# Moving the early units' U1 pieces from the Vector engine to ScalarE staging plus a GpSimd add in the FFN phase

A Trainium2 kernel in raw Bass, reviewed for correctness before it was run.

## The reference

~~~python
import numpy as np
import jax
import jax.numpy as jnp
def _softmax(x, axis=-1):
    return jax.nn.softmax(x, axis=axis)
def _gelu(x):
    return jax.nn.gelu(x, approximate=True)
def _silu(x):
    return jax.nn.silu(x)
def _sigmoid(x):
    return jax.nn.sigmoid(x)
def _layernorm(x, axis=-1, eps=1e-05):
    m = jnp.mean(x, axis=axis, keepdims=True)
    v = jnp.var(x, axis=axis, keepdims=True)
    return (x - m) / jnp.sqrt(v + eps)
def _scatter_add(tgt, idx, src, axis=0):
    return tgt.at[idx].add(src)
def _segment_sum(src, seg, n):
    return jax.ops.segment_sum(src, seg, n)
kernel_name = 'mk_gnn_ffn_d1_gnn_r8_933d51'
def setup_inputs(seed: int=0):
    np.random.seed(seed)
    _w = jnp.asarray
    def _rec_inputs():
        import jax
        import jax.numpy as jnp
        _gk = jax.random.key(seed)
        x = -8.776e-05 + 1 * jax.random.normal(jax.random.fold_in(_gk, 1), (1250, 512), jnp.float32)
        src = jax.random.randint(jax.random.fold_in(_gk, 2), (20000,), 0, 1250, jnp.int32)
        dst = jax.random.randint(jax.random.fold_in(_gk, 3), (20000,), 0, 1250, jnp.int32)
        _o = jnp.argsort(dst, stable=True)
        src = src[_o]
        dst = dst[_o]
        return (x, src, dst)
    x, src, dst = _rec_inputs()
    def _L0_gnn_setup():
        import jax, jax.numpy as jnp
        import numpy as np
        N_NODES = 1250
        N_EDGES = 20000
        D_IN = 512
        D_OUT = 512
        LEAKY_SLOPE = 0.01
        EPS = 1e-12
        key = jax.random.key(seed)
        k1, k2, k3, k4, k5, k6 = jax.random.split(key, 6)
        x = jax.random.normal(k1, (N_NODES, D_IN), dtype=jnp.float32)
        src = jax.random.randint(k2, (N_EDGES,), 0, N_NODES, dtype=jnp.int64)
        dst = jax.random.randint(k3, (N_EDGES,), 0, N_NODES, dtype=jnp.int64)
        scale = 1.0 / np.sqrt(D_IN)
        W_self = jax.random.normal(k4, (D_IN, D_OUT), dtype=jnp.float32) * scale
        W_neigh = jax.random.normal(k5, (D_IN, D_OUT), dtype=jnp.float32) * scale
        b = jax.random.normal(k6, (D_OUT,), dtype=jnp.float32) * scale
        return {'x': x, 'src': src, 'dst': dst, 'W_self': W_self, 'W_neigh': W_neigh, 'b': b}
    _L0_gnn_all = _L0_gnn_setup()
    _L0_gnn_in = {k: v for k, v in _L0_gnn_all.items() if k in ('W_self', 'W_neigh', 'b')}
    del _L0_gnn_all
    def _L0_ffn_setup():
        import jax, jax.numpy as jnp
        import numpy as np
        DIM = 512
        FFN_DIM = 1408
        GROUP = 128
        EPS = 1e-05
        def _quantize_weight(w, group_size):
            o, i = w.shape
            wg = w.reshape(o, i // group_size, group_size)
            scale = jnp.mean(jnp.abs(wg), axis=-1, keepdims=True) + EPS
            wq = jnp.clip(jnp.round(wg / scale), -1.0, 1.0) * scale
            return wq.reshape(o, i)
        def _bitlinear(x, w, group_size=GROUP):
            wq = w + jax.lax.stop_gradient(_quantize_weight(w, group_size) - w)
            return jnp.einsum('bsd,fd->bsf', x, wq)
        key = jax.random.key(seed)
        k_x, k_g, k_u, k_d = jax.random.split(key, 4)
        x = jax.random.normal(k_x, (8, 512, DIM), dtype=jnp.float32)
        sd_in = 1.0 / np.sqrt(DIM)
        sd_ffn = 1.0 / np.sqrt(FFN_DIM)
        w_gate = jax.random.normal(k_g, (FFN_DIM, DIM), dtype=jnp.float32) * sd_in
        w_up = jax.random.normal(k_u, (FFN_DIM, DIM), dtype=jnp.float32) * sd_in
        w_down = jax.random.normal(k_d, (DIM, FFN_DIM), dtype=jnp.float32) * sd_ffn
        return {'x': x, 'w_gate': w_gate, 'w_up': w_up, 'w_down': w_down}
    _L0_ffn_all = _L0_ffn_setup()
    _L0_ffn_in = {k: v for k, v in _L0_ffn_all.items() if k in ('w_gate', 'w_up', 'w_down')}
    del _L0_ffn_all
    return {'x': x, 'src': src, 'dst': dst, 'L0_gnn_W_self': _L0_gnn_in['W_self'], 'L0_gnn_W_neigh': _L0_gnn_in['W_neigh'], 'L0_gnn_b': _L0_gnn_in['b'], 'L0_ffn_w_gate': _L0_ffn_in['w_gate'], 'L0_ffn_w_up': _L0_ffn_in['w_up'], 'L0_ffn_w_down': _L0_ffn_in['w_down']}
def reference(x, src, dst, L0_gnn_W_self, L0_gnn_W_neigh, L0_gnn_b, L0_ffn_w_gate, L0_ffn_w_up, L0_ffn_w_down):
    import jax
    import jax.numpy as jnp
    def _L0_gnn_ref(x, src, dst, W_self, W_neigh, b):
        import jax, jax.numpy as jnp
        import numpy as np
        N_NODES = 1250
        N_EDGES = 20000
        D_IN = 512
        D_OUT = 512
        LEAKY_SLOPE = 0.01
        EPS = 1e-12
        msg_sum = jax.ops.segment_sum(x[src], dst, num_segments=N_NODES)
        deg = jax.ops.segment_sum(jnp.ones((src.shape[0],), x.dtype), dst, num_segments=N_NODES)
        neigh = msg_sum / jnp.maximum(deg, 1.0)[:, None]
        h = x @ W_self + neigh @ W_neigh + b
        h = jnp.where(h >= 0, h, LEAKY_SLOPE * h)
        norm = jnp.sqrt(jnp.sum(h * h, axis=1, keepdims=True))
        return h / jnp.maximum(norm, EPS)
    def _L0_ffn_ref(x, w_gate, w_up, w_down):
        import jax, jax.numpy as jnp
        import numpy as np
        DIM = 512
        FFN_DIM = 1408
        GROUP = 128
        EPS = 1e-05
        def _quantize_weight(w, group_size):
            o, i = w.shape
            wg = w.reshape(o, i // group_size, group_size)
            scale = jnp.mean(jnp.abs(wg), axis=-1, keepdims=True) + EPS
            wq = jnp.clip(jnp.round(wg / scale), -1.0, 1.0) * scale
            return wq.reshape(o, i)
        def _bitlinear(x, w, group_size=GROUP):
            wq = w + jax.lax.stop_gradient(_quantize_weight(w, group_size) - w)
            return jnp.einsum('bsd,fd->bsf', x, wq)
        gate = _bitlinear(x, w_gate)
        up = _bitlinear(x, w_up)
        h = jax.nn.silu(gate) * up
        return _bitlinear(h, w_down)
    x = x + _L0_gnn_ref(_layernorm(x, axis=-1), src, dst, L0_gnn_W_self, L0_gnn_W_neigh, L0_gnn_b)
    x = x + _L0_ffn_ref(_layernorm(x, axis=-1)[None], L0_ffn_w_gate, L0_ffn_w_up, L0_ffn_w_down)[0]
    return x
_drawn_inputs = setup_inputs
def setup_inputs(seed=0):
    import zlib
    import numpy as np
    out = dict(_drawn_inputs(seed))
    spreads = {}
    factors = {'L0_gnn_W_neigh': 5.211, 'L0_gnn_b': 8.0}
    for name, (base, spread) in spreads.items():
        noise = np.random.default_rng([zlib.crc32(name.encode()), seed]).standard_normal(out[name].shape)
        drawn = base * np.exp(spread * noise) if base else spread * noise
        out[name] = jnp.asarray(drawn.astype(out[name].dtype))
    for name, factor in factors.items():
        out[name] = (out[name] * factor).astype(out[name].dtype)
    return out
~~~

## The kernel before

This version passed the check below.

Parts that the change does not touch are left out, as marked.

~~~python
from contextlib import ExitStack
import concourse.bass as bass
from concourse import mybir
F32 = mybir.dt.float32
F32R = mybir.dt.float32r
BF16 = mybir.dt.bfloat16
U16 = mybir.dt.uint16
I32 = mybir.dt.int32
ALU = mybir.AluOpType
ACT = mybir.ActivationFunctionType
P = 128
WIN = 50
ROUND = 12582912.0
LN_EPS = 1e-5
NORM_EPS = 1e-12
Q_EPS = 1e-5
SLOPE = 0.01
def gnn_ffn(nc, x, src, dst, w_self, w_neigh, bias, w_gate, w_up, w_down, out):
    N, D = x.shape
    E = src.shape[0]
    F = w_gate.shape[0]
    TP = 125
    NT = N // TP
    KD = D // P
    NF = F // P
    NC = -(-E // P)
    NCP = 160
    EPD = E // N
    SC = 5
    NB = 1 + NC // SC
    LASTB = N - WIN
    WINS = [(0, 14), (4, 22), (11, 31), (18, 40), (24, 50)]
    WINS_0 = [(0, 14), (4, 30)]
    WINS_N = [(8, 31), (17, 38), (26, 45), (35, 50), (45, 50)]
    HOTW = NT * max(b - a for a, b in WINS)
    assert (N, D, E, F) == (TP * NT, 512, EPD * N, 1408) and NC == 157 == 2 + SC * (NB - 1) and NT * WIN <= 512
    HOT = 7
    RW = 4 * P
    RAWS = 4
    DEG = [(0, 3), (3, 6), (6, NT)]
    DEG_SLOT = [36, 57]
    DEG_BLOCKS = [11, 20]
    CHECK, FLAG = 20, 27
    DEG_COL = 500
    TQ = 126
    CT = [(0, 3), (3, 6), (6, NT)]
    CW = 512
# ... lines 48 to 77 left out
    SB, SBS = 8, 3
    hot_src = place("hot_src", [P, SBS, SB, P], BF16, "tq_d")
    MAGS = 2
# ... lines 81 to 152 left out
    with ExitStack() as ctx:
        bank = [ctx.enter_context(nc.psum_tensor(f"bank{i}", [P, 512], F32)) for i in range(8)]
        def bf(i):
            return bank[i][:, :].bitcast(BF16)
        def sem(name):
            return ctx.enter_context(nc.semaphore(name))
        const_done = sem("const_done")
        edges_in = sem("edges_in")
        LN_GROUPS = [(0, 1), (1, 2), (2, 4), (4, NT)]
# ... lines 162 to 195 left out
        SLOTS = 8 * NT
        FIRST = 6
# ... lines 198 to 223 left out
        JOBS = len(job_load)
        load_end = [sum(n for _, n in loads[:l + 1]) for l in range(len(loads))]
        assert JOBS == 3 * NF * KD
        def tq_of(j):
# ... lines 228 to 243 left out
        GB, GC = 50, 32
        GK, GQ = N // GB, NCP // GC
# ... lines 246 to 249 left out
        gen_taken = sem("gen_taken")
        deg_rows = sem("deg_rows")
        deg_row_out = sem("deg_row_out")
        deg_ready = sem("deg_ready")
        rdeg_done = sem("rdeg_done")
        n_ready = sem("n_ready")
        hsum = sem("hsum")
        leaky = sem("leaky")
        squares = sem("squares")
        norms = sem("norms")
        inv_done = sem("inv_done")
        x1_done = sem("x1_done")
        stats1 = sem("stats1")
        root1 = sem("root1")
        rstd1 = sem("rstd1")
        normed1 = sem("normed1")
        x1n_T = sem("x1n_T")
        def x1_bank(t):
            return bank[t % 2 if t < 7 else 7]
        xhi_done = sem("xhi_done")
        xlo_done = sem("xlo_done")
        NL = len(loads) - LOADS1
        def down_jobs(n):
            lo, hi = (LOADS1 + max(0, min(NL, 3 * i // 2)) for i in (n, n + 1))
            return range(load_end[lo - 1], load_end[hi - 1])
        UNITS = [(0, 0), (0, 1), (1, 0), (1, 1), (0, 2), (1, 2)]
        UNITS += [(f, c) for f in range(2, NF - 3) for c in range(3)] + [(f, c) for c in (2, 0, 1) for f in range(NF - 3, NF)]
        NU = len(UNITS)
        assert NU == 3 * NF and CT[2][1] * TQ <= CW + CT[2][0] * TQ
        unit = {fc: u for u, fc in enumerate(UNITS)}
        first_of = [min(unit[f, c] for c in range(3)) for f in range(NF)]
        last_of = [max(unit[f, c] for c in range(3)) for f in range(NF)]
        LAG = 3
        TURN = ["G0", "U0", "D1", "G1", "U1", "D2", "G2", "U2", "D3", "G3", "U3", "D0"]
        def by_act(u, what):
            if what == "O":
                return u in (6, 8, 0, 1)
            return what in ("G0", "U0") or what in ("D1", "D3")[:2 if u < NU - 1 else 0]
        def width(u):
            a, b = CT[UNITS[u][1]]
            return (b - a) * TQ
        def before(u):
            f, c = UNITS[u]
            return unit.get((f - 1, c))
        turn_of = {}
        pieces = []
        FINAL = [unit[NF - 1, c] for c in (2, 0, 1)]
        for n in range(NU + LAG):
            for what in TURN:
                u = n - LAG if what[0] == "D" else n
                if 0 <= u < NU:
                    pieces.append((u, what))
                    turn_of[u, what] = n
            for u in FINAL:
                if n == {FINAL[0]: FINAL[0] + LAG + 1, FINAL[1]: NU + LAG - 2, FINAL[2]: NU + LAG - 1}[u]:
                    for t in range(*CT[UNITS[u][1]]):
                        pieces.append((t, "O"))
                        turn_of[t, "O"] = n
        index = {p: i for i, p in enumerate(pieces)}
        RING = [2, 6, 1, 0, 4, 3, 5]
        added = {}
        for p in pieces:
            if by_act(*p) and (p[1] == "O" or p[1][0] == "D" and UNITS[p[0]][0]):
                added[p] = len(added) + 1
        out_of = {t: v for v in FINAL for t in range(*CT[UNITS[v][1]])}
        stage = {}
        slot_before = {}
        for p in added:
            o = {"D1": 0, "D3": 1}[p[1]] if p[1] != "O" else len([q for q in stage if q[1] == "O"]) % 2
            same = [q for q in stage if stage[q][0] == o]
            stage[p] = (o, len(same) % 2)
            if len(same) >= 2:
                slot_before[p] = same[-2]
        took = {}
        for i, p in enumerate(pieces):
            took[p] = 1 + sum(by_act(*q) == by_act(*p) for q in pieces[:i])
        BANK7 = {(0, "U3"): ("X", 7), (1, "U1"): ("T", 1, 0), (1, "U3"): ("X", 8), (2, "U1"): ("T", 0, 1), (2, "U3"): ("X", 9),
                 (3, "U3"): ("T", 1, 1), (4, "U3"): ("T", 2, 0), (6, "U3"): ("T", 3, 0), (7, "U3"): ("T", 2, 1),
                 (8, "U3"): ("T", 3, 1)}
        for f in range(3, NF - 3):
            BANK7[first_of[f], "U3"] = ("T", f + 1, 0)
            if f < NF - 4:
                BANK7[last_of[f], "U3"] = ("T", f + 1, 1)
        for v, what in ((NU - 11, ("T", NF - 1, 0)), (NU - 10, ("T", NF - 2, 0)), (NU - 9, ("T", NF - 3, 1)),
                        (NU - 8, ("T", NF - 1, 1)), (NU - 7, ("T", NF - 2, 1))):
            BANK7[v, "U3"] = what
        t_slot = [f % 2 for f in range(NF - 1)] + [2]
        through7 = [("T", 0, 0)] + [BANK7[e] for e in sorted(BANK7)]
        turn_T = {e: i for i, e in enumerate(e for e in through7 if e[0] == "T")}
        piece_ready = sem("piece_ready")
        act_took = sem("act_took")
        dve_took = sem("dve_took")
        silu_done = sem("silu_done")
        h_done = sem("h_done")
        hhi_done = sem("hhi_done")
        hlo_done = sem("hlo_done")
        d_added = sem("d_added")
        t_ready = sem("t_ready")
        t_done = sem("t_done")
        def sg_of(u):
            return (sg[:, u % 2, :] if u < NU - 1 else bank[7])[:, 0:width(u)]
        def hh_of(u):
            return (hh[:, u % 2, :] if u < NU - 1 else bank[7])[:, 0:width(u)]
        def took_sem(u, what):
            return act_took if by_act(u, what) else dve_took
        def bank_of(u, what):
            return bank[RING[index[u, what] % len(RING)]]
        def nodes_of(u):
            a, b = CT[UNITS[u][1]]
            return slice(a * TQ, b * TQ)
        def job_of(u, what):
            f, k = UNITS[u][0], int(what[1])
            return {"G": KD * f + k, "U": KD * (NF + f) + k, "D": 2 * KD * NF + down_order.index((k, f))}[what[0]]
        def general_dve(dve, any_outside):
            with dve.If(any_outside):
# ... lines 365 to 367 left out
                with dve.Fori(0, GK) as k:
                    with dve.Fori(0, GQ) as q:
# ... lines 370 to 377 left out
                        nc.vector.scalar_tensor_tensor(out=key[:, 0:GC], in0=src_hi[:, cs], scalar=float(GB),
                                                       in1=tmp[:, 0:GC], op0=ALU.mult, op1=ALU.add)
                        dve.drain()
                        nc.vector.scalar_tensor_tensor(out=tmp[:, 0:GC], in0=key[:, 0:GC], scalar=1.0, in1=win0[:, 0:GC],
                                                       op0=ALU.add, op1=ALU.mult)
                        dve.drain()
                        nc.vector.tensor_scalar(key[:, 0:GC], tmp[:, 0:GC], 1.0, None, ALU.subtract)
# ... lines 385 to 438 left out
        def _(sp):
# ... lines 440 to 462 left out
            for t, what in pieces:
                if what == "O":
                    if by_act(t, what):
                        sp.wait_ge(d_added, added[t, what])
                    else:
                        sp.wait_ge(dve_took, took[t, what])
                    sp.dma_start(out[t * TP:t * TP + 112, :], x_sb[0:112, t, :]).then_inc(out_done, 16)
                    if out_of[t] != NU - 1:
                        sp.dma_start(out[t * TP + 112:(t + 1) * TP, :], x_sb[112:TP, t, :]).then_inc(out_done, 16)
            sp.wait_ge(out_done, 32 * NT)
        @block.gpsimd
        def _(pool):
            nc.gpsimd.memset(e_i[:], -1).then_inc(const_done, 1)
            nc.gpsimd.memset(ident[:], 1.0).then_inc(const_done, 1)
            nc.gpsimd.memset(ident_b[:], 1.0).then_inc(const_done, 1)
            pool.wait_ge(const_done, 3)
            for m in (ident, ident_b):
                nc.gpsimd.affine_select(out=m[:], in_=m[:], compare_op=ALU.is_equal, fill=0.0, base=0,
                                        pattern=[[-1, P]], channel_multiplier=1).then_inc(const_done, 1)
            nc.gpsimd.memset(win0[:], 0.0).then_inc(const_done, 1)
            nc.gpsimd.iota(iota[:], pattern=[[1, 512]], base=0, channel_multiplier=0,
                           allow_small_or_imprecise_dtypes=True).then_inc(const_done, 1)
            nc.gpsimd.iota(blk0[:], pattern=[[GB, GK]], base=0, channel_multiplier=0,
                           allow_small_or_imprecise_dtypes=True).then_inc(const_done, 1)
            nc.gpsimd.memset(ones[:], 1.0).then_inc(const_done, 1)
            nc.gpsimd.memset(eps[:], LN_EPS).then_inc(const_done, 1)
            nc.gpsimd.memset(xn[:], 0.0).then_inc(const_done, 1)
            for j, (lo, hi) in enumerate(WINS):
                nc.gpsimd.iota(iota_w[j][:], pattern=[[WIN, NT], [1, hi - lo]], base=lo, channel_multiplier=0,
                               allow_small_or_imprecise_dtypes=True).then_inc(rows_set, 1)
            nc.gpsimd.memset(a_t[:, :, LASTB:N].bitcast(F32), 0.0).then_inc(zeroed, 1)
            nc.gpsimd.memset(base_f[:, 0:1], 0.0).then_inc(zeroed, 1)
            nc.gpsimd.memset(base_f[:, NB - 1:NB], float(LASTB)).then_inc(zeroed, 1)
            for k, wins in ((0, WINS_0), (NB - 1, WINS_N)):
                for j, (lo, hi) in enumerate(wins):
                    c = first_chunk[k] + j
                    nc.gpsimd.memset(win_lo[:, c:c + 1], float(lo)).then_inc(rows_set, 1)
                    nc.gpsimd.memset(win_hi[:, c:c + 1], float(hi - 1)).then_inc(rows_set, 1)
            for j, (lo, hi) in enumerate(WINS):
                cs = slice(first_chunk[1] + j, first_chunk[NB - 1], SC)
                nc.gpsimd.memset(win_lo[:, cs], float(lo)).then_inc(rows_set, 1)
                nc.gpsimd.memset(win_hi[:, cs], float(hi - 1)).then_inc(rows_set, 1)
            nc.gpsimd.memset(gap_w[:], WIN - 1.0).then_inc(rows_set, 1)
            nc.gpsimd.memset(least[:], 0.0).then_inc(rows_set, 1)
            pool.wait_ge(rows_set, SC + 2 * (len(WINS_0) + len(WINS_N) + SC) + 2)
            nc.gpsimd.memset(gap_w[:, 0:1], WINS_0[-1][1] - 1.0).then_inc(rows_set, 1)
            for c, k in enumerate(DEG_BLOCKS):
                nc.gpsimd.memset(least[:, k - 1:k], DEG[c][1] * TP + 1.0).then_inc(rows_set, 1)
            def scales_of(l):
                js = slice(load_end[l] - loads[l][1], load_end[l])
                pool.wait_ge(abs_done, load_end[l])
                nc.gpsimd.tensor_scalar(thr[:, js], absum[:, js], 0.5 / P, 0.5 * Q_EPS, ALU.mult, ALU.add).then_inc(scales, 1)
            for l in range(LOADS1):
                scales_of(l)
            pool.wait_ge(bias_in, 16)
            pool.wait_ge(joined, NB - 1)
            for t in range(NT):
                pool.wait_ge(z_out, t + 1)
                nc.gpsimd.tensor_tensor(z[:, t, :], z[:, t, :], bias_b[0:TP, :], ALU.add).then_inc(z_done, 1)
            for l in range(LOADS1, len(loads)):
                scales_of(l)
            nc.gpsimd.tensor_scalar(nscale[:], absum[:], 1.0 / P, Q_EPS, ALU.mult, ALU.add).then_inc(nscales, 1)
            def add_down(u, what):
                p = (u, what)
                o, slot = stage[p]
                pool.wait_ge(act_took, took[p])
                if (before(u), what) in added:
                    pool.wait_ge(d_added, added[before(u), what])
                to = acc[:, int(what[1]), nodes_of(u)]
                nc.gpsimd.tensor_tensor(to, to, d_one[:, o, slot, 0:width(u)], ALU.add).then_inc(d_added, 1)
            for n in range(NU + LAG):
                if 1 <= n < NU:
                    u = n - 1
                    w = width(u)
                    pool.wait_ge(silu_done, u + 1)
                    pool.wait_ge(dve_took, took[u, "U3"])
                    if u >= 2:
                        pool.wait_ge(hlo_done, u - 1)
                    nc.gpsimd.tensor_tensor(hh[:, u % 2, 0:w], sg[:, u % 2, 0:w], u_acc[:, u % 2, 0:w], ALU.mult).then_inc(h_done, 1)
                if (n - LAG, "D1") in added:
                    add_down(n - LAG, "D1")
                if 1 <= n < NU:
                    u = n - 1
                    w = width(u)
                    pool.wait_ge(hhi_done, u + 1)
                    if u >= h_slots:
                        pool.wait_ge(piece_ready, index[u - h_slots, "D0"] + 1)
                    nc.gpsimd.tensor_tensor(h_lo[:, u % h_slots, 0:w], hh[:, u % 2, 0:w], h_hi[:, u % h_slots, 0:w].bitcast(F32),
                                            ALU.subtract).then_inc(hlo_done, 1)
                if (n - LAG, "D3") in added:
                    add_down(n - LAG, "D3")
                for p in added:
                    if p[1] == "O" and turn_of[p] == n:
                        o, slot = stage[p]
                        pool.wait_ge(act_took, took[p])
                        nc.gpsimd.tensor_tensor(x_sb[:, p[0], :], x_sb[:, p[0], :], d_one[0:TP, o, slot, 0:D],
                                                ALU.add).then_inc(d_added, 1)
        @block.scalar
        def _(act):
            def layernorm_root(g, ready, var, sdev, done):
                a, b = g
                act.wait_ge(ready, b)
                nc.scalar.activation(sdev[0:TP, a:b], var[0:TP, a:b, 1], ACT.Sqrt, bias=eps[0:TP, :]).then_inc(done, 1)
            def spread_src(b):
                if b >= SBS:
# ... lines 568 to 574 left out
            def abs_of(j):
                l, i = job_load[j]
                act.wait_ge(raw_in[l % RAWS], 16 * (l // RAWS + 1))
                if i == 0 and l >= MAGS:
                    act.wait_ge(ternary, load_end[l - MAGS])
                if j == JOBS1:
# ... lines 581 to 587 left out
            for slot in range(SLOTS + 8):
# ... lines 589 to 591 left out
                if slot == FIRST + 1:
                    act.wait_ge(prep, 9)
                    _, bases = nc.values_load_multi_w_load_instructions(
                        base_i[0:1, :], engines=[act.engine], min_val=0, max_val=LASTB,
                        skip_runtime_bounds_check_because="base_f is clamped to 0..LASTB on the chip")
                for b in batches_in(slot):
                    spread_src(b)
# ... lines 599 to 606 left out
                if slot == 11:
                    layernorm_root(LN_GROUPS[3], stats, mv, sd, root)
                if i == 6 and t < NT:
                    act.wait_ge(y_ready, t + 1)
                    nc.scalar.activation(y_hi[:, t, :], bank[4 + t % 2][0:TP, :], ACT.Copy).then_inc(yhi_done, 1)
                if i == 2 and 1 <= t <= NT:
                    act.wait_ge(z_ready, t)
                    nc.scalar.activation(z[:, t - 1, :], bank[6][0:TP, :], ACT.Copy).then_inc(z_out, 1)
                if i == 5 and t + 1 < NT:
                    act.wait_ge(xn_T, t + 2)
                    nc.scalar.activation(xnT[:, t + 1, 0:KD * TP], bank[3][:, 0:KD * TP], ACT.Copy).then_inc(xnT_done, 1)
                if slot < SLOTS:
                    for j in jobs_in(slot, 6):
                        abs_of(j)
                    for k in blocks_ending(slot):
# ... lines 622 to 624 left out
                        if k == 0:
                            act.wait_ge(zeroed, 3)
                            to, cols = a_t[:, :, 0:WINS_0[-1][1]], slice(0, WINS_0[-1][1])
                        else:
                            act.wait_ge(block_out, k)
                            to, cols = a_t[:, :, 1:N][:, :, bass.ds(bases[k], WIN - 1)], slice(1, WIN)
                        nc.scalar.activation(to, bank[k % 3][0:TP, 0:NT * WIN].rearrange("p (s d) -> p s d", d=WIN)[:, :, cols],
                                             ACT.Copy).then_inc(block_out, 1)
                    if slot - 1 in DEG_SLOT:
# ... lines 634 to 658 left out
            for n in range(NT):
# ... lines 660 to 664 left out
                    act.wait_ge(squares, n)
                nc.scalar.activation(bank[3][0:TP, :], z[:, n, :], ACT.Square, accum_out=ss[0:TP, n:n + 1]).then_inc(squares, 1)
                act.wait_ge(squares, n + 1)
                nc.scalar.activation(nrm[0:TP, n:n + 1], ss[0:TP, n:n + 1], ACT.Sqrt).then_inc(norms, 1)
                if n >= 1:
                    root_of(n - 1)
                if n == NT - 1:
                    normalize1(n - 2)
                    x1_high(n - 3)
                else:
                    if n >= 3:
                        x1_high(n - 3)
                    if n >= 2:
                        normalize1(n - 2)
                if n == 0:
                    degree_out(2)
                for j in down_jobs(n):
                    abs_of(j)
            def take(u, what, to):
                if took[u, what] == 1:
                    act.wait_ge(nscales, 1)
                act.wait_ge(piece_ready, index[u, what] + 1)
                j = job_of(u, what)
                nc.scalar.activation(to, bank_of(u, what)[:, 0:width(u)], ACT.Copy, scale=nscale[:, j:j + 1]).then_inc(act_took, 1)
            for n in range(NU + LAG):
                if n < NU:
                    w = width(n)
                    if n >= 2:
                        act.wait_ge(silu_done, n - 1)
                    take(n, "G0", g_acc[:, n % 2, 0:w])
                    if n >= 2:
                        act.wait_ge(h_done, n - 1)
                    take(n, "U0", u_acc[:, n % 2, 0:w])
                if n == 0:
                    normalize1(NT - 2)
                    x1_high(7)
                if n == 1:
                    root_of(NT - 1)
                if n == 2:
                    normalize1(NT - 1)
                if 1 <= n <= NU:
                    u = n - 1
                    wu = width(u)
                    act.wait_ge(dve_took, took[u, "G3"])
                    nc.scalar.activation(sg_of(u), g_acc[:, u % 2, 0:wu], ACT.Silu).then_inc(silu_done, 1)
                for what in ("D1", "D2", "D3"):
                    v = n - LAG
                    if 0 <= v and by_act(v, what):
                        o = int(what[1])
                        if (v, what) not in added:
                            take(v, what, acc[:, o, nodes_of(v)])
                        else:
                            if (v, what) in slot_before:
                                act.wait_ge(d_added, added[slot_before[v, what]])
                            take(v, what, d_one[:, stage[v, what][0], stage[v, what][1], 0:width(v)])
                    if what == "D2" and n - 1 > 4 and (n - 1, "U3") in BANK7:
                        ternary_out(*BANK7[n - 1, "U3"][1:])
                    if what == "D2" and 1 <= n <= NU:
                        act.wait_ge(h_done, u + 1)
                        if u >= h_slots:
                            act.wait_ge(piece_ready, index[u - h_slots, "D0"] + 1)
                        nc.scalar.activation(h_hi[:, u % h_slots, 0:wu], hh_of(u), ACT.Copy).then_inc(hhi_done, 1)
                if n == 1:
                    ternary_out(1, 0)
                    x1_high(8)
                elif n == 2:
                    ternary_out(0, 1)
                    x1_high(9)
                elif n in (3, 4) and (n, "U3") in BANK7:
                    ternary_out(*BANK7[n, "U3"][1:])
                for p in added:
                    if p[1] == "O" and turn_of[p] == n:
                        o, slot = stage[p]
                        if p in slot_before:
                            act.wait_ge(d_added, added[slot_before[p]])
                        act.wait_ge(piece_ready, index[p] + 1)
                        nc.scalar.activation(d_one[0:TP, o, slot, 0:D], bank_of(*p)[0:TP, :], ACT.Copy).then_inc(act_took, 1)
            for t in range(*CT[UNITS[NU - 1][1]]):
                act.wait_ge(dve_took, took[t, "O"])
                nc.scalar.dma_start(out[t * TP + 112:(t + 1) * TP, :], x_sb[112:TP, t, :]).then_inc(out_done, 16)
        @block.vector
        def _(dve):
# ... lines 747 to 784 left out
            link(nc.vector.tensor_scalar(tmp[:], srcs, (TP - 1) / 2, 1.0 / TP, ALU.subtract, ALU.mult))
            link(nc.vector.tensor_scalar(src_hi[:], tmp[:], ROUND, ROUND, ALU.add, ALU.subtract))
            link(nc.vector.scalar_tensor_tensor(out=src_lo[:], in0=src_hi[:], scalar=-float(TP), in1=srcs, op0=ALU.mult, op1=ALU.add))
            dve.wait_ge(zeroed, 3)
            link(nc.vector.tensor_scalar(base_f[:, 1:NB - 1], firsts[:, first_chunk[1]:first_chunk[NB - 1]:SC], float(LASTB), 0.0,
# ... lines 790 to 804 left out
            def check_windows():
                dve.wait_ge(rows_set, SC + 2 * (len(WINS_0) + len(WINS_N) + SC) + 5)
                cs = slice(0, first_chunk[NB - 2])
                link(nc.vector.tensor_tensor(win_lo[:, 0:NC], rel[:, 0:NC], win_lo[:, 0:NC], ALU.subtract))
# ... lines 809 to 826 left out
            def join(k):
# ... lines 828 to 832 left out
                nc.vector.tensor_tensor(to, bank[k % 3][0:TP, 0:NT * WIN].rearrange("p (s d) -> p s d", d=WIN)[:, :, cols],
                                        to.bitcast(F32), ALU.add).then_inc(joined, 1)
            for slot in range(SLOTS + 8):
                t, i = divmod(slot, 8)
# ... lines 837 to 852 left out
                if slot < SLOTS:
                    for c in chunks_in(slot + 1):
# ... lines 855 to 861 left out
                        k, lo, hi = window(c)
                        numbers, to = iota_w[c - first_chunk[k]][:] if 0 < k < NB - 1 else None, hot_dst[:, c % HOT, 0:NT * (hi - lo)]
                        if numbers is None:
                            numbers = iota[:, 0:NT * WIN].rearrange("p (s d) -> p s d", d=WIN)[:, :, lo:hi]
                            to = to.rearrange("p (s d) -> p s d", d=hi - lo)
                        nc.vector.tensor_scalar(to, numbers, key[:, c:c + 1], None, ALU.is_equal).then_inc(hot_made, 1)
                if slot == FIRST + 2:
                    dve.wait_ge(prep, 9)
                    _, bases = nc.values_load_multi_w_load_instructions(
                        base_i[0:1, :], engines=[dve.engine], min_val=0, max_val=LASTB,
                        skip_runtime_bounds_check_because="base_f is clamped to 0..LASTB on the chip")
                for k in blocks_ending(slot - 2):
                    if k:
# ... lines 875 to 892 left out
            def neighbour_sum(t):
                dve.wait_ge(n_ready, t + 1)
                dve.wait_ge(z_done, t + 1)
                nc.vector.scalar_tensor_tensor(out=z[:, t, :], in0=bank[4 + t % 2][0:TP, :], scalar=rdeg[0:TP, t:t + 1],
                                               in1=z[:, t, :], op0=ALU.mult, op1=ALU.add).then_inc(hsum, 1)
            def leak(t):
                dve.wait_ge(hsum, t + 1)
                nc.vector.scalar_tensor_tensor(out=z[:, t, :], in0=z[:, t, :], scalar=SLOPE, in1=z[:, t, :],
                                               op0=ALU.mult, op1=ALU.max).then_inc(leaky, 1)
            def residual(t, between=None):
# ... lines 903 to 909 left out
                nc.vector.scalar_tensor_tensor(out=x_sb[:, t, :], in0=z[:, t, :], scalar=inv[0:TP, t:t + 1],
                                               in1=x_sb[:, t, :], op0=ALU.mult, op1=ALU.add).then_inc(x1_done, 1)
                dve.wait_ge(x1_done, t + 1)
                nc.vector.bn_stats(bn[0:TP, t, :], x_sb[:, t, :]).then_inc(bn_done, 1)
# ... lines 914 to 917 left out
                nc.vector.reciprocal(rs1[0:TP, t:t + 1], sd1[0:TP, t:t + 1]).then_inc(rstd1, 1)
                dve.wait_ge(rstd1, 2 * t + 1)
                nc.vector.scalar_tensor_tensor(out=shift[0:TP, t:t + 1], in0=mv1[0:TP, t, 0:1], scalar=-1.0, in1=rs1[0:TP, t:t + 1],
                                               op0=ALU.mult, op1=ALU.mult).then_inc(rstd1, 1)
            def x1_low(t):
                dve.wait_ge(xhi_done, t + 1)
                nc.vector.tensor_tensor(x1_lo[:, t, 0:KD * TQ], x1_bank(t)[:, 0:KD * TQ],
                                        x1_hi[:, t, :, :].rearrange("p k s -> p (k s)").bitcast(F32),
                                        ALU.subtract).then_inc(xlo_done, 1)
            for n in range(NT):
                neighbour_sum(n)
                if n >= 1:
                    residual(n - 1, between=n)
                else:
                    leak(n)
                if n >= 2:
                    shift1(n - 2)
                if n >= 4:
                    x1_low(n - 4)
                for j in down_jobs(n - 1):
                    ternary_of(j)
                if n == 2:
                    inverse_degrees(DEG[2][0], DEG[2][1], 3, 2)
            shift1(NT - 2)
            x1_low(6)
            def take(u, what):
                w, k, j = width(u), int(what[1]), job_of(u, what)
                to = {"G": g_acc[:, u % 2, 0:w], "U": u_acc[:, u % 2, 0:w], "D": acc[:, k, nodes_of(u)]}[what[0]]
                if took[u, what] == 1:
                    dve.wait_ge(nscales, 1)
                dve.wait_ge(piece_ready, index[u, what] + 1)
                if what in ("G1", "U1"):
                    dve.wait_ge(act_took, took[u, what[0] + "0"])
                elif what[0] != "D":
                    dve.wait_ge(dve_took, took[u, what[0] + str(k - 1)])
                elif (before(u), what) in added:
                    dve.wait_ge(d_added, added[before(u), what])
                elif UNITS[u][0]:
                    dve.wait_ge(dve_took, took[before(u), what])
                if what[0] == "D" and UNITS[u][0] == 0:
                    nc.vector.tensor_scalar(to, bank_of(u, what)[:, 0:w], nscale[:, j:j + 1], None, ALU.mult).then_inc(dve_took, 1)
                else:
                    nc.vector.scalar_tensor_tensor(out=to, in0=bank_of(u, what)[:, 0:w], scalar=nscale[:, j:j + 1], in1=to,
                                                   op0=ALU.mult, op1=ALU.add).then_inc(dve_took, 1)
            def low_of_h(u):
                w = width(u)
                dve.wait_ge(hhi_done, u + 1)
                dve.wait_ge(hlo_done, u)
                nc.vector.tensor_tensor(h_lo[:, u % h_slots, 0:w], hh_of(u), h_hi[:, u % h_slots, 0:w].bitcast(F32),
                                        ALU.subtract).then_inc(hlo_done, 1)
            for n in range(NU + LAG):
                for what in TURN:
                    u = n - LAG if what[0] == "D" else n
                    if 0 <= u < NU and not by_act(u, what):
                        take(u, what)
                    if n == 3 and what == "U1":
                        x1_low(9)
                    if n == NU - 1 and what == "U3":
                        dve.wait_ge(silu_done, NU)
                        dve.wait_ge(dve_took, took[n, "U3"])
                        dve.wait_ge(h_done, NU - 1)
                        nc.vector.tensor_tensor(hh_of(n), sg_of(n), u_acc[:, n % 2, 0:width(n)], ALU.mult).then_inc(h_done, 1)
                    if n == NU and what == "D2":
                        low_of_h(NU - 1)
                if n == 0:
                    residual(NT - 1)
                    x1_low(7)
# ... lines 985 to 987 left out
                for t, what in pieces:
                    if what == "O" and n == turn_of[t, what] and not by_act(t, what):
                        dve.wait_ge(piece_ready, index[t, what] + 1)
                        nc.vector.tensor_tensor(x_sb[:, t, :], bank_of(t, what)[0:TP, :], x_sb[:, t, :],
                                                ALU.add).then_inc(dve_took, 1)
        @block.tensor
        def _(pe):
            def transpose_xn(t, ready, to, done, n=TP):
                pe.wait_ge(ready, t + 1)
                for k in range(KD):
                    last = nc.tensor.transpose(to[:, k * n:(k + 1) * n], xn[0:n, t % 2, k * P:(k + 1) * P], ident[0:n, 0:n])
                last.then_inc(done, 1)
            def add_chunk(c):
                pe.wait_ge(hot_made, c + 1)
                k, lo, hi = window(c)
                if c == first_chunk[k] and k >= 3:
                    if k == 3:
                        pe.wait_ge(block_out, 1)
# ... lines 1006 to 1014 left out
            for slot in range(SLOTS):
                t, i = divmod(slot, 8)
                if i == 0:
# ... lines 1018 to 1022 left out
                    if t >= 2:
                        pe.wait_ge(ylo_done, t - 1)
                if i == 4 and t >= 1:
                    pe.wait_ge(z_out, t)
                if slot == 4:
# ... lines 1028 to 1044 left out
                k, half = i % 4, i // 4
                to = bank[6 if half else 4 + t % 2]
                last = nc.tensor.matmul(to[0:TP, :], xnT[:, t, k * TP:(k + 1) * TP], w_sb[:, k, half * D:(half + 1) * D],
                                        start=k == 0, stop=k == KD - 1)
# ... lines 1049 to 1111 left out
            for i, (u, what) in enumerate(pieces):
                if i >= len(RING):
                    old = pieces[i - len(RING)]
                    pe.wait_ge(took_sem(*old), took[old])
                else:
                    pe.wait_ge(*{2: (joined, NB - 1), 6: (z_out, NT), 0: (xlo_done, 7), 1: (xlo_done, 6), 4: (hsum, NT - 1),
                                 3: (squares, NT), 5: (hsum, NT)}[RING[i]])
                if what == "O":
                    v = out_of[u]
                    pe.wait_ge(dve_took, took[v, "D0"])
                    for o in range(1, KD):
                        if by_act(v, f"D{o}"):
                            pe.wait_ge(d_added, added[v, f"D{o}"])
                    for k in range(KD):
                        last = nc.tensor.transpose(bank_of(u, what)[0:TP, k * P:(k + 1) * P], acc[:, k, u * TQ:u * TQ + TP], ident[:])
# ... lines 1127 to 1153 left out
_INS = ["x", "src", "dst", "L0_gnn_W_self", "L0_gnn_W_neigh", "L0_gnn_b", "L0_ffn_w_gate", "L0_ffn_w_up", "L0_ffn_w_down"]
def kernel(**inputs):
# ... lines 1156 to 1160 left out
    for name in _INS:
        a = np.ascontiguousarray(inputs[name])
        arrays[f"in_{name}"] = a
        args.append(nc.dram_tensor(f"in_{name}", a.shape, mybir.dt.from_np(a.dtype), kind="ExternalInput").ap())
    shape = arrays["in_x"].shape
    args.append(nc.dram_tensor("out_x", shape, F32, kind="ExternalOutput").ap())
# ... lines 1167 to 1170 left out
~~~

## The change

In the first units of the FFN the Vector engine is still busy with the last nodes' residual and low-part work, so the change takes one accumulation step off it. For units below `EARLY = 5`, ScalarE scales the U1 piece out of PSUM into a `d_one` staging slot, and GpSimd adds that slot into `u_acc`. The existing `added`, `stage` and `slot_before` tables are extended to cover U1, and the Vector engine's U2 then waits on `d_added` instead of its own count. Five units are chosen so that the GpSimd adds of U1 finish before the first staged down pieces begin.

~~~diff
--- before.py
+++ after.py
@@ -279,13 +279,14 @@
         unit = {fc: u for u, fc in enumerate(UNITS)}
         first_of = [min(unit[f, c] for c in range(3)) for f in range(NF)]
         last_of = [max(unit[f, c] for c in range(3)) for f in range(NF)]
         LAG = 3
+        EARLY = 5
         TURN = ["G0", "U0", "D1", "G1", "U1", "D2", "G2", "U2", "D3", "G3", "U3", "D0"]
         def by_act(u, what):
             if what == "O":
                 return u in (6, 8, 0, 1)
-            return what in ("G0", "U0") or what in ("D1", "D3")[:2 if u < NU - 1 else 0]
+            return what in ("G0", "U0") or what == "U1" and u < EARLY or what in ("D1", "D3")[:2 if u < NU - 1 else 0]
         def width(u):
             a, b = CT[UNITS[u][1]]
             return (b - a) * TQ
         def before(u):
@@ -308,15 +309,15 @@
         index = {p: i for i, p in enumerate(pieces)}
         RING = [2, 6, 1, 0, 4, 3, 5]
         added = {}
         for p in pieces:
-            if by_act(*p) and (p[1] == "O" or p[1][0] == "D" and UNITS[p[0]][0]):
+            if by_act(*p) and (p[1] in ("O", "U1") or p[1][0] == "D" and UNITS[p[0]][0]):
                 added[p] = len(added) + 1
         out_of = {t: v for v in FINAL for t in range(*CT[UNITS[v][1]])}
         stage = {}
         slot_before = {}
         for p in added:
-            o = {"D1": 0, "D3": 1}[p[1]] if p[1] != "O" else len([q for q in stage if q[1] == "O"]) % 2
+            o = {"D1": 0, "D3": 1, "U1": 0}[p[1]] if p[1] != "O" else len([q for q in stage if q[1] == "O"]) % 2
             same = [q for q in stage if stage[q][0] == o]
             stage[p] = (o, len(same) % 2)
             if len(same) >= 2:
                 slot_before[p] = same[-2]
@@ -530,8 +531,13 @@
                     pool.wait_ge(d_added, added[before(u), what])
                 to = acc[:, int(what[1]), nodes_of(u)]
                 nc.gpsimd.tensor_tensor(to, to, d_one[:, o, slot, 0:width(u)], ALU.add).then_inc(d_added, 1)
             for n in range(NU + LAG):
+                if (n, "U1") in added:
+                    o, slot = stage[n, "U1"]
+                    pool.wait_ge(act_took, took[n, "U1"])
+                    to = u_acc[:, n % 2, 0:width(n)]
+                    nc.gpsimd.tensor_tensor(to, to, d_one[:, o, slot, 0:width(n)], ALU.add).then_inc(d_added, 1)
                 if 1 <= n < NU:
                     u = n - 1
                     w = width(u)
                     pool.wait_ge(silu_done, u + 1)
@@ -694,8 +700,13 @@
                     take(n, "G0", g_acc[:, n % 2, 0:w])
                     if n >= 2:
                         act.wait_ge(h_done, n - 1)
                     take(n, "U0", u_acc[:, n % 2, 0:w])
+                    if by_act(n, "U1"):
+                        o, slot = stage[n, "U1"]
+                        if (n, "U1") in slot_before:
+                            act.wait_ge(d_added, added[slot_before[n, "U1"]])
+                        take(n, "U1", d_one[:, o, slot, 0:w])
                 if n == 0:
                     normalize1(NT - 2)
                     x1_high(7)
                 if n == 1:
@@ -947,8 +958,10 @@
                     dve.wait_ge(nscales, 1)
                 dve.wait_ge(piece_ready, index[u, what] + 1)
                 if what in ("G1", "U1"):
                     dve.wait_ge(act_took, took[u, what[0] + "0"])
+                elif (u, what[0] + str(k - 1)) in added:
+                    dve.wait_ge(d_added, added[u, what[0] + str(k - 1)])
                 elif what[0] != "D":
                     dve.wait_ge(dve_took, took[u, what[0] + str(k - 1)])
                 elif (before(u), what) in added:
                     dve.wait_ge(d_added, added[before(u), what])
~~~

## The check

The check is the build for the chip, then a run in the instruction-level simulator with its race detector on. The run must end, and the outputs must be finite and agree with the reference within bounds. The ways it can end:

A. it passes
B. a data race: two accesses to the same memory (SBUF, PSUM or DRAM) that nothing orders, a PSUM bank conflict among them
C. a semaphore race: a wait that different increments can meet, or an increment or clear that is not ordered with a wait and can change what the wait sees
D. deadlock or hang: instructions wait on each other for ever, whether the build finds the cycle, the simulator stops, or the run times out
E. NaN or inf turns up in an output or on the way
F. wrong values: finite, but they differ from the reference by more than the check allows
G. a read of memory that was never written or still holds another tile's data, or an access out of bounds
H. the build refuses the kernel: no space, an operand or instruction that the hardware rules do not allow, or a check of the builder such as low-precision accumulation
I. the chip stops the program with an error

## The review, before the run

**Order of `d_added`.** Only GpSimd increments it. U1(0..4) get values 1..5. D pieces enter `added` only for f > 0, first at unit 2 in turn 5, with D1 = 6 and D3 = 7. GpSimd issues its adds in that same order, so `EARLY = 5` keeps this counter correct.

**Order of `act_took`.** `took` numbers ScalarE's pieces in `pieces` order, which follows `TURN`: G0, U0, D1, G1, U1, and so on. ScalarE must therefore drain in that order.
- The new `take(n, "U1", ...)` sits directly after U0, ahead of the `for what in ("D1", "D2", "D3")` loop.
- Turns 0 to 2 have no D pieces, so the numbers hold: 1..3, 4..6, 7..9.
- In turn 3 the table says G0(3)=10, U0(3)=11, D1(0)=12, U1(3)=13, D3(0)=14. ScalarE actually runs G0, U0, U1(3), Silu(2), D1(0), D3(0). The twelfth increment is therefore U1(3), and D1(0) is the thirteenth.
- Turn 4 repeats this: D1(1)=17 and U1(4)=18 are swapped.

**Who trusts 12.** PE reuses a bank after `pe.wait_ge(took_sem(*old), took[old])`.
- D1(0) has index 26, so it is in `RING[5]`, bank 3. Index 33, G3(3), writes the same bank and waits for `act_took >= 12`.
- That count is reached when U1(3) completes. ScalarE still has Silu(2) to run, with its wait on `dve_took`, before it reads bank 3 for D1(0).
- No other visible wait puts ScalarE's D1(0) before PE's G3(3). Between U1(3) and G3(3) PE has only four pieces, so a real overlap is plausible as well.
- In turn 4, D1(1) at index 38 and G3(4) at index 45 share bank 0 in the same way.

This is the place that deserves the least trust: a PE write and a ScalarE read of one PSUM bank with nothing ordering them.

**Vector `take`, new branch.** `elif (u, what[0] + str(k - 1)) in added` is meant for U2, but D2 also matches it, since `(u, "D1")` is in `added` for f > 0 and `u < NU - 1`.
- D2 then waits for the D1 add and skips `dve.wait_ge(dve_took, took[before(u), what])`, which protected its read of `acc[:, 2, ...]`.
- While G and U pieces run, G3's wait on G2 in the preceding turn covers the gap.
- In the tail it does not. NU is 33 and units 30, 31, 32 are f = 8, 9, 10 of c = 1. D2(31) reads what D2(30) wrote, with only `low_of_h` and D0(30) between them.
- D0(30) waits on a far older count, and `low_of_h` waits on ScalarE and GpSimd counters. The D1(31) chain does not include D2(30). This is a second unordered read after write, on one engine; the Trainium skill's VectorE page says program order does not make that safe.

**Deadlock.**
- GpSimd in turn 3 waits for 13, so it waits for D1(0). ScalarE reaches D1(0) before its `h_done` wait under D2, so there is no cycle.
- D2's extra wait on D1's add depends only on earlier turns of the Vector engine.
- U1(3) waits for `d_added >= 2`, which was met in turn 1.

**Safe.**
- `u_acc`: GpSimd's wait on U1's number covers U0 and the staging write, even with the swap. U2 waits for `d_added`.
- `d_one` slots alternate, and `slot_before` guards their reuse. Width 504 was already needed by D1.
- U1's own bank is safe: D0(0) at index 35 waits for 13, which is after U1(3).
- Numerics are unchanged apart from rounding of multiply then add. GpSimd touches only SBUF here.

**Not visible.** `d_one` is now used from turn 0 instead of turn 5, and its placement is in omitted lines. If it overlays an earlier buffer, that could be one more race.

Chances: A 3%, B 86%, C 3%, D 3%, E 0.5%, F 3%, G 0.5%, H 0.5%, I 0.5%.

Forecast: B

## The result

The version failed with a data race.

~~~text
PsumBankConflict: PSUM bank conflict (core 0): PE WRITE(bank3) and the earlier Activation READ(bank3) both use PSUM bank 3, partitions 0-31, and nothing orders them: the earlier instruction is Activation instruction #292 and engine PE is only synchronized with Activation instructions through #290. Two engines may not access one 2048-byte PSUM bank within the same 32-partition quadrant at the same time, reads included and whether or not their bytes overlap (here partitions 0-127 on Activation and 0-127 on PE): the bank is one single-ported RAM per partition and the hardware does not arbitrate. On trn2 the NEFF runs to completion and NRT reports TRAINIUM_NC_ERROR_TYPE_PSUM_COLLISION (NRT_EXEC_COMPLETED_WITH_ERR, code 1004), a colliding read can return corrupted data and a colliding Activation or DVE write is mostly dropped; measured for every pairing of a PE write, an Activation read or write and a DVE read or write in one block, clean across quadrants and across banks. Order the two with a semaphore wait, or put them on different banks. (neuron-cc's scheduler fences such pairs, in a pass concourse does not run; Tile serializes the accesses to each PSUM bank.)
Prior Instruction I-1705 : ACT Activation wait:S[piece_ready]>=27 out=[dt.float32@acc_90_set+1260:[[5040, 128], [1, 378]]] in=[dt.float32@bank3_set:[[512, 128], [1, 378]], 0, dt.float32@nscale_107_set+121:[[132, 128], [1, 1]], 0] func=ActivationFunctionType.Copy  update:S[act_took]++1
Current Instruction I-5895 :  PE Matmult wait:S[act_took]>=12 out=[dt.float32@bank3_set:[[512, 128], [1, 378]]] in=[dt.float32r@x1_hi_80_set+1890:[[5040, 128], [504, 3], [1, 126]], dt.float32r@t_gu_88_set+1408:[[3072, 128], [1, 128]]] start_tensor_calc=True stop_tensor_calc=False tile_size=(128, 128) tile_position=(0, 0) 
~~~

## The repair

A later version passed the same check. Against the failing version:

~~~diff
--- before.py
+++ after.py
@@ -526,33 +526,33 @@
             def add_down(u, what):
                 p = (u, what)
                 o, slot = stage[p]
                 pool.wait_ge(act_took, took[p])
                 if (before(u), what) in added:
                     pool.wait_ge(d_added, added[before(u), what])
                 to = acc[:, int(what[1]), nodes_of(u)]
                 nc.gpsimd.tensor_tensor(to, to, d_one[:, o, slot, 0:width(u)], ALU.add).then_inc(d_added, 1)
             for n in range(NU + LAG):
-                if (n, "U1") in added:
-                    o, slot = stage[n, "U1"]
-                    pool.wait_ge(act_took, took[n, "U1"])
-                    to = u_acc[:, n % 2, 0:width(n)]
-                    nc.gpsimd.tensor_tensor(to, to, d_one[:, o, slot, 0:width(n)], ALU.add).then_inc(d_added, 1)
                 if 1 <= n < NU:
                     u = n - 1
                     w = width(u)
                     pool.wait_ge(silu_done, u + 1)
                     pool.wait_ge(dve_took, took[u, "U3"])
                     if u >= 2:
                         pool.wait_ge(hlo_done, u - 1)
                     nc.gpsimd.tensor_tensor(hh[:, u % 2, 0:w], sg[:, u % 2, 0:w], u_acc[:, u % 2, 0:w], ALU.mult).then_inc(h_done, 1)
                 if (n - LAG, "D1") in added:
                     add_down(n - LAG, "D1")
+                if (n, "U1") in added:
+                    o, slot = stage[n, "U1"]
+                    pool.wait_ge(act_took, took[n, "U1"])
+                    to = u_acc[:, n % 2, 0:width(n)]
+                    nc.gpsimd.tensor_tensor(to, to, d_one[:, o, slot, 0:width(n)], ALU.add).then_inc(d_added, 1)
                 if 1 <= n < NU:
                     u = n - 1
                     w = width(u)
                     pool.wait_ge(hhi_done, u + 1)
                     if u >= h_slots:
                         pool.wait_ge(piece_ready, index[u - h_slots, "D0"] + 1)
                     nc.gpsimd.tensor_tensor(h_lo[:, u % h_slots, 0:w], hh[:, u % 2, 0:w], h_hi[:, u % h_slots, 0:w].bitcast(F32),
                                             ALU.subtract).then_inc(hlo_done, 1)
                 if (n - LAG, "D3") in added:
@@ -695,23 +695,18 @@
             for n in range(NU + LAG):
                 if n < NU:
                     w = width(n)
                     if n >= 2:
                         act.wait_ge(silu_done, n - 1)
                     take(n, "G0", g_acc[:, n % 2, 0:w])
                     if n >= 2:
                         act.wait_ge(h_done, n - 1)
                     take(n, "U0", u_acc[:, n % 2, 0:w])
-                    if by_act(n, "U1"):
-                        o, slot = stage[n, "U1"]
-                        if (n, "U1") in slot_before:
-                            act.wait_ge(d_added, added[slot_before[n, "U1"]])
-                        take(n, "U1", d_one[:, o, slot, 0:w])
                 if n == 0:
                     normalize1(NT - 2)
                     x1_high(7)
                 if n == 1:
                     root_of(NT - 1)
                 if n == 2:
                     normalize1(NT - 1)
                 if 1 <= n <= NU:
                     u = n - 1
@@ -722,18 +717,23 @@
                     v = n - LAG
                     if 0 <= v and by_act(v, what):
                         o = int(what[1])
                         if (v, what) not in added:
                             take(v, what, acc[:, o, nodes_of(v)])
                         else:
                             if (v, what) in slot_before:
                                 act.wait_ge(d_added, added[slot_before[v, what]])
                             take(v, what, d_one[:, stage[v, what][0], stage[v, what][1], 0:width(v)])
+                    if what == "D1" and n < NU and by_act(n, "U1"):
+                        o, slot = stage[n, "U1"]
+                        if (n, "U1") in slot_before:
+                            act.wait_ge(d_added, added[slot_before[n, "U1"]])
+                        take(n, "U1", d_one[:, o, slot, 0:width(n)])
                     if what == "D2" and n - 1 > 4 and (n - 1, "U3") in BANK7:
                         ternary_out(*BANK7[n - 1, "U3"][1:])
                     if what == "D2" and 1 <= n <= NU:
                         act.wait_ge(h_done, u + 1)
                         if u >= h_slots:
                             act.wait_ge(piece_ready, index[u - h_slots, "D0"] + 1)
                         nc.scalar.activation(h_hi[:, u % h_slots, 0:wu], hh_of(u), ACT.Copy).then_inc(hhi_done, 1)
                 if n == 1:
                     ternary_out(1, 0)
@@ -953,20 +953,20 @@
             x1_low(6)
             def take(u, what):
                 w, k, j = width(u), int(what[1]), job_of(u, what)
                 to = {"G": g_acc[:, u % 2, 0:w], "U": u_acc[:, u % 2, 0:w], "D": acc[:, k, nodes_of(u)]}[what[0]]
                 if took[u, what] == 1:
                     dve.wait_ge(nscales, 1)
                 dve.wait_ge(piece_ready, index[u, what] + 1)
                 if what in ("G1", "U1"):
                     dve.wait_ge(act_took, took[u, what[0] + "0"])
-                elif (u, what[0] + str(k - 1)) in added:
-                    dve.wait_ge(d_added, added[u, what[0] + str(k - 1)])
+                elif what == "U2" and (u, "U1") in added:
+                    dve.wait_ge(d_added, added[u, "U1"])
                 elif what[0] != "D":
                     dve.wait_ge(dve_took, took[u, what[0] + str(k - 1)])
                 elif (before(u), what) in added:
                     dve.wait_ge(d_added, added[before(u), what])
                 elif UNITS[u][0]:
                     dve.wait_ge(dve_took, took[before(u), what])
                 if what[0] == "D" and UNITS[u][0] == 0:
                     nc.vector.tensor_scalar(to, bank_of(u, what)[:, 0:w], nscale[:, j:j + 1], None, ALU.mult).then_inc(dve_took, 1)
                 else:
~~~

## Which parts matter

Each of these was run through the same check:

- only the part of the repair at lines 535 to 539 (from `if (n, "U1") in added:`) of the failing version: deadlocked ("DeadlockException: Deadlock detected! / simulate(): machine quiescent with 11 timeline(s) still parked — deadlock: /   core 0 I-1653: parked on SemWait { wait: SyncWait { sync_type: semaphore, id: 158, ant_name: Some("stats1"), wait_mode: sem_ge_imm, wait_value: Some(10), wait_reg: None }, receive_overhead_ns: 8 }")
- only the part of the repair at lines 550 to 550 (from `if 1 <= n < NU:`) of the failing version: failed with a data race ("RaceCondition: Single-core race (core 0) / READ(u_acc_85) without proper synchronization with prior op WRITE(u_acc_85) which is Pool instruction #99, but this READ is only synchronized with Pool instructions through #98. / Prior Instruction I-383 :  PL TensorTensor wait:S[act_took]>=3 out=[dt.float32@u_acc_85_set:[[1024, 128], [1, 378]]] in=[dt.float32@u_acc_85_set:[[1024, 128], [1, 378]], dt.float32@d_one_91_set:[[2048, 128], [1, 378]]] op=AluOpType.add  update:S[d_added]++1")
- only the part of the repair at lines 704 to 708 (from `if by_act(n, "U1"):`) of the failing version: read memory that it had not written, or went out of bounds ("RuntimeError: Attempt to read data for sbuf tensor d_one_91 (id: 48) accessed memory that's potentially conflicting with /   - a_t_77 (line 60, ")
- only the part of the repair at lines 731 to 731 (from `if what == "D2" and n - 1 > 4 and (n - 1, "U3") in BANK7:`) of the failing version: failed with a data race ("PsumBankConflict: PSUM bank conflict (core 0): Activation READ(bank0) and the earlier PE WRITE(bank0) both use PSUM bank 0, partitions 0-31, and nothing orders them: the earlier instruction is PE instruction #587 and engine Activation is only synchronized with PE instructions through #581. Two engines may not access one 2048-byte PSUM bank within the same 32-partition quadrant at the same time, reads included and whether or not their bytes overlap (here partitions 0-127 on PE and 0-127 on Activation): the bank is one single-ported RAM per partition and t")
- the repair without its part at lines 535 to 539 (from `if (n, "U1") in added:`) of the failing version: failed with a data race ("RaceCondition: Single-core race (core 0) / READ(u_acc_85) without proper synchronization with prior op WRITE(u_acc_85) which is Pool instruction #99, but this READ is only synchronized with Pool instructions through #98. / Prior Instruction I-383 :  PL TensorTensor wait:S[act_took]>=3 out=[dt.float32@u_acc_85_set:[[1024, 128], [1, 378]]] in=[dt.float32@u_acc_85_set:[[1024, 128], [1, 378]], dt.float32@d_one_91_set:[[2048, 128], [1, 378]]] op=AluOpType.add  update:S[d_added]++1")
- the repair without its part at lines 550 to 550 (from `if 1 <= n < NU:`) of the failing version: deadlocked ("DeadlockException: Deadlock detected! / simulate(): machine quiescent with 12 timeline(s) still parked — deadlock: /   core 0 I-1651: parked on SemWait { wait: SyncWait { sync_type: semaphore, id: 158, ant_name: Some("stats1"), wait_mode: sem_ge_imm, wait_value: Some(10), wait_reg: None }, receive_overhead_ns: 8 }")

## Why

**The fault.** Two orders have to agree and do not. The table `took[p] = 1 + sum(by_act(*q) == by_act(*p) for q in pieces[:i])` numbers ScalarE's pieces in `TURN` order, where D1 comes before U1. ScalarE's program now runs `take(n, "U1", d_one[:, o, slot, 0:w])` right after U0, ahead of the loop that takes D1.

Turns 0 to 2 have no D piece, so their numbers 1 to 9 hold. In turn 3 the table gives G0(3)=10, U0(3)=11, D1(0)=12, U1(3)=13, D3(0)=14. ScalarE actually runs G0(3), U0(3), U1(3), Silu(2), D1(0), the `h_hi` copy, D3(0). The twelfth increment is therefore U1(3).

**How the message arises.** The first three turns hold eight pieces each, so turn 3 starts at index 24. D1(0) is 26 and G3(3) is 33. Both fall on `RING[5]`, bank 3.
- The Activation waits `S[piece_ready]>=27`, which is index 26 plus 1, and its output starts at 1260, the start of `acc[:, 1, ...]`. It is D1(0).
- The PE instruction waits `S[act_took]>=12`. Its `x1_hi` offset 1890 is 3·504 + 3·126, so node tile 3 and k = 3. That fits G3 of unit 3, (1, 1).
- PE is synchronized through Activation #290 and the read is #292. That matches U1(3), Silu(2), D1(0).

The same swap occurs in turn 4: D1(1)=17 and U1(4)=18, with indices 38 and 45 both on bank 0. No message shows that one.

**What removes it.** The two ScalarE hunks belong together. One deletes the take after U0. The other re-inserts it under `if what == "D1" and n < NU and by_act(n, "U1"):`, after D1. Turn 3 then issues D1(0) as 12 and U1(3) as 13, so the unchanged PE wait means what the table says. This restores an ordering; it does not silence the check.

Neither half works alone:
- Only the deletion leaves GpSimd adding a `d_one` slot that was never written. That run stopped on a read of `d_one_91` memory that may conflict with `a_t_77`.
- Only the insertion takes U1 twice. That run stopped on a bank 0 conflict.

**The GpSimd hunks** move the U1 add behind the `hh` product and the D1 add. Their halves are also inseparable.
- With no add left, the simulated run deadlocked, whether alone or as the repair without line 550. On the Vector engine U2(0), waiting for `d_added >= 1`, stands before `residual(NT - 1)`. On ScalarE `root_of(NT - 1)` comes in turn 1. The parked `stats1` wait for 10 fits ScalarE waiting there for that residual, while GpSimd's turn 1 waits on `silu_done`, which ScalarE raises after `root_of`, and then on U3(0).
- With the add done twice, the second GpSimd add reads `u_acc` with no wait for the first, and `u_acc` races.

These runs show that halves fail. They do not show that the move is needed. By the code, `d_added` order is the same either way, because D adds begin in turn 5 and U1 adds end in turn 4. The ScalarE pair without the move was not run.

**The Vector hunk** narrows the branch to `what == "U2"`. It has nothing to do with this message. It concerns D2, which had lost its wait on `took[before(u), what]`. At D2(31), the code shows no substitute for the wait on D2(30). Whether the check would have objected there was not run, since the bank conflict came first.

## On a chip

It can do harm: the tool message and the Trainium skill's PSUM page say that a PE write and a ScalarE read of one bank and quadrant at the same time raise a collision error (code 1004). The message says that the read can return corrupted data, and the page that colliding readers mostly get wrong data. If the matmul instead finished before the late read, D1(0) would take G3(3)'s values, which follows from the code. How often the two would meet in time is not shown.

## The review in hindsight

The review named the fault that the check reported, down to bank 3, the two pieces and the count of 12.

The deciding step was to write ScalarE's actual order beside the table's numbers for the first turn with a D piece: "ScalarE actually runs G0, U0, U1(3), Silu(2), D1(0), D3(0)". It then asked which wait relied on the number 12 and found index 33 on the same ring slot as index 26. The message's #290 and #292 match that sequence.

Its second finding, that the new Vector branch also catches D2, is supported by the repair narrowing that line to U2. The review states it as "a second unordered read after write", but no run isolates it, so it stands on the code alone.

The open point about `d_one`'s placement is partly answered. A part run's message shows a possible conflict with `a_t_77`. The repaired version, which also uses `d_one` from turn 0, passed.

## What to carry to other kernels

When a semaphore's wait values come from a table over a planned order, check that the engine that increments it issues its instructions in exactly that order. List each trip in which a kind of work joins or drops out; here turns 0 to 2 agreed and turn 3 did not. A swapped pair leaves the total count right, so look for the waiter that needs the specific instruction behind a number, PSUM bank reuse above all.
